# A change to a kernel

A Trainium2 kernel in Tile for eight cores. Each change is traced through the code before it is run; then its result is given, and at the end why.

## The inputs

From the reference program:

~~~python
kernel_name = 'mk_xattn_seq_d2_seqx_r2_ea539b'
~~~

The reference program's inputs, by name, type and shape, before any split over the cores:

~~~text
x: bfloat16 [4, 1024, 512]
ctx_768: bfloat16 [4, 1024, 384]
L0_xattn_Wq: bfloat16 [512, 1024]
L0_xattn_Wk: bfloat16 [384, 1024]
L0_xattn_Wv: bfloat16 [384, 1024]
L0_xattn_Wo: bfloat16 [1024, 512]
L0_xattn_bo: bfloat16 [512]
L0_xattn_gamma: bfloat16 [512]
L0_xattn_beta: bfloat16 [512]
L1_xattn_norm_w: bfloat16 [512]
L1_xattn_wq: bfloat16 [512, 512]
L1_xattn_wkv: bfloat16 [384, 1024]
L1_xattn_wout: bfloat16 [512, 512]
~~~

## The kernel

This version passes the check below.

~~~python
import ml_dtypes
import numpy as np
from collections import deque
from contextlib import ExitStack
from concourse import bass, mybir
from concourse.libnrt import PhysicalAddress, logical_to_physical_core_id
from concourse.kernels.custom_comms.operand import get_peer_info
F32 = mybir.dt.float32
BF = mybir.dt.bfloat16
ALU = mybir.AluOpType
ACTF = mybir.ActivationFunctionType
AX = mybir.AxisListType
ET = mybir.EngineType
P = 128
SHIFT = 30.0
GROUPS = [list(range(8))]
def input_shard_spec():
    return {
        "x": (("core_a", "core_b"), "hbm", None),
        "ctx_768": (("core_a", "core_b"), "hbm", None),
    }
def _rope_tables():
    inv_freq = 1.0 / 10000.0 ** (np.arange(0, 32, 2, dtype=np.float32) / 32)
    t = np.arange(1024, dtype=np.float32)
    fr = np.einsum("i,j->ij", t, inv_freq).astype(np.float32)
    c, s = np.cos(fr), np.sin(fr)
    return np.ascontiguousarray(np.concatenate([c, c, -s, s], axis=-1).astype(ml_dtypes.bfloat16))
def _phys(arm, rank):
    base = arm.logical - arm.logical % 8
    phys = logical_to_physical_core_id(base + rank, arm.node_id_4)
    return PhysicalAddress.from_phys(phys, node_id=arm.node_id_4)
def _peer(arm, sender, rank):
    return get_peer_info(sender, _phys(arm, rank))
def kernel(tc, ins, outs):
    nc = tc.nc
    out = outs[0]
    pid = nc.sync.partition_id()
    half = pid % 2
    x_d = ins["x"].rearrange("a t d -> (a t) d")
    ctx_d = ins["ctx_768"].rearrange("a t d -> (a t) d")
    rope = nc.inline_tensor(_rope_tables(), name="rope_tab")
    ident_d = nc.inline_tensor(np.eye(128).astype(ml_dtypes.bfloat16), name="ident_tab")
    with ExitStack() as es:
        sb = es.enter_context(tc.tile_pool(name="sb", bufs=1))
        wk2 = es.enter_context(tc.tile_pool(name="wk2", bufs=2))
        pP = es.enter_context(tc.tile_pool(name="pP", bufs=6))
        psS = es.enter_context(tc.psum_pool(name="psS", bufs=3))
        psA = es.enter_context(tc.psum_pool(name="psA", bufs=1))
        psM = es.enter_context(tc.psum_pool(name="psM", bufs=1))
        mhalf = sb.tile([P, 16], F32, name="mhalf")
        nc.gpsimd.memset(mhalf[:], -0.5)
        ident = sb.tile([P, P], BF, name="ident")
        gb = sb.tile([P, 8], F32, name="gb")
        gam, bet = gb[:, 0:4], gb[:, 4:8]
        nw = sb.tile([P, 4], F32, name="nw")
        bo = sb.tile([P, 512], BF, name="bo")
        x_sb = sb.tile([P, 4, 512], BF, name="x_sb")
        ctx_sb = sb.tile([P, 4, 384], BF, name="ctx_sb")
        wk_sb = sb.tile([P, 3, 1024], BF, name="wk_sb")
        wq_sb = sb.tile([P, 4, 1024], BF, name="wq_sb", tag="wq")
        wv_sb = sb.tile([P, 3, 1024], BF, name="wv_sb")
        wo_sb = sb.tile([P, 8, 512], BF, name="wo_sb")
        w1q_sb = sb.tile([P, 4, 512], BF, name="w1q_sb")
        w1kv_sb = sb.tile([P, 3, 1024], BF, name="w1kv_sb")
        w1o_sb = sb.tile([P, 4, 512], BF, name="w1o_sb")
        rtab = sb.tile([P, 4, 4, 16], BF, name="rtab")
        x_r = x_d[:, :].rearrange("(n p) d -> p n d", p=P)
        ctx_r = ctx_d[:, :].rearrange("(n p) d -> p n d", p=P)
        wk_r = ins["L0_xattn_Wk"].rearrange("(k p) n -> p k n", p=P)
        wq_r = ins["L0_xattn_Wq"].rearrange("(k p) n -> p k n", p=P)
        wv_r = ins["L0_xattn_Wv"].rearrange("(k p) n -> p k n", p=P)
        small = sb.tile([P, 12], BF, name="small")
        nc.sync.dma_start(x_sb[:, 0:2, :], x_r[:, 0:2, :])
        nc.scalar.dma_start(ident[:], ident_d[:, :])
        nc.scalar.dma_start(ctx_sb[:], ctx_r)
        with nc.allow_non_contiguous_dma(reason="small"):
            nc.sync.dma_start(small[:, 0:4], ins["L0_xattn_gamma"].rearrange("(k p) -> p k", p=P))
            nc.sync.dma_start(small[:, 4:8], ins["L0_xattn_beta"].rearrange("(k p) -> p k", p=P))
        nc.sync.dma_start(wk_sb[:, :, 0:256], wk_r[:, :, 0:256])
        nc.scalar.dma_start(wq_sb[:, :, 0:256], wq_r[:, :, 0:256])
        nc.sync.dma_start(wv_sb[:, :, 0:512], wv_r[:, :, 0:512])
        nc.sync.dma_start(wk_sb[:, :, 256:1024], wk_r[:, :, 256:1024])
        nc.sync.dma_start(wq_sb[:, :, 256:1024], wq_r[:, :, 256:1024])
        nc.sync.dma_start(x_sb[:, 2:4, :], x_r[:, 2:4, :])
        nc.sync.dma_start(wv_sb[:, :, 512:1024], wv_r[:, :, 512:1024])
        with nc.allow_non_contiguous_dma(reason="small"):
            nc.sync.dma_start(small[:, 8:12], ins["L1_xattn_norm_w"].rearrange("(k p) -> p k", p=P))
        nc.sync.dma_start(bo[:], ins["L0_xattn_bo"].rearrange("(o n) -> o n", o=1).broadcast_to([P, 512]))
        nc.sync.dma_start(rtab[:].rearrange("p n a b -> p n (a b)"),
                          rope[bass.ds(half * 512, 512), :].rearrange("(n p) c -> p n c", p=P))
        nc.sync.dma_start(w1kv_sb[:], ins["L1_xattn_wkv"].rearrange("(k p) n -> p k n", p=P))
        nc.sync.dma_start(wo_sb[:], ins["L0_xattn_Wo"].rearrange("(k p) n -> p k n", p=P))
        nc.sync.dma_start(w1q_sb[:], ins["L1_xattn_wq"].rearrange("(k p) n -> p k n", p=P))
        nc.sync.dma_start(w1o_sb[:], ins["L1_xattn_wout"].rearrange("(k p) n -> p k n", p=P))
        KN, VN = 4 * 512, 4 * 8 * 65
        ctxT = sb.tile([P, 3, 512], BF, name="ctxT")
        hT = sb.tile([P, 4, 512], BF, name="hT", tag="hT")
        KVo = [sb.tile([P, KN + VN], BF, name=f"KVo{g}") for g in range(2)]
        KVr = [sb.tile([P, KN + VN], BF, name=f"KVr{g}") for g in range(2)]
        QT = sb.tile([P, 8, 512], BF, name="QT")
        part = sb.tile([P, 8, 260], F32, name="part", tag="part")
        O = sb.tile([P, 4, 1024], BF, name="O", tag="O")
        OT = sb.tile([P, 8, 512], BF, name="OT", tag="OT")
        x1 = sb.tile([P, 4, 512], F32, name="x1")
        K1N, V1N = 4 * 512, 4 * 16 * 33
        KV1o = sb.tile([P, K1N + V1N], BF, name="KV1o")
        KV1r = sb.tile([P, K1N + V1N], BF, name="KV1r")
        Q1z = sb.tile([P, 4, 4, 2, 128], BF, name="Q1z")
        q1t = sb.tile([P, 4, 2, 512], BF, name="q1t")
        k1n = sb.tile([P, 4, 512], BF, name="k1n", tag="k1n")
        R0 = sb.tile([P, 16, 4], F32, name="R0")
        R1 = sb.tile([P, 4, 16], F32, name="R1")
        def kt_ap(t, g, p4):
            return t[g][:, p4 * 512:(p4 + 1) * 512]
        def v_ap(t, g):
            return t[g][:, KN:KN + VN].rearrange("p (k h d) -> p k h d", k=4, d=65)
        def v1_ap(t):
            return t[:, K1N:K1N + V1N].rearrange("p (k h d) -> p k h d", k=4, d=33)
        for g in range(2):
            nc.vector.memset(v_ap(KVo, g)[:, :, :, 64:65], 1.0)
        nc.vector.memset(v1_ap(KV1o)[:, :, :, 32:33], 1.0)
        def ring(name, shape, dt):
            return psS.tile(shape, dt, name=name, tag="S")
        def mbank(name, shape, dt):
            return psM.tile(shape, dt, name=name, tag="M")
        def ecopy(eng, dst, src):
            if eng == "a":
                nc.scalar.copy(dst, src)
            else:
                nc.vector.tensor_copy(dst, src)
        st = sb.tile([P, 4, 6], F32, name="st")
        mv = sb.tile([P, 4, 2], F32, name="mv")
        rstd = sb.tile([P, 4], F32, name="rstd")
        xh = sb.tile([P, 4, 512], BF, name="xh", tag="xh")
        def layernorm(b):
            for n in (2 * b, 2 * b + 1):
                nc.vector.bn_stats(st[:, n, :], x_sb[:, n, :])
                nc.vector.bn_aggr(mv[:, n, :], st[:, n, :])
            sl = slice(2 * b, 2 * b + 2)
            nc.vector.tensor_scalar(rstd[:, sl], mv[:, sl, 1], 1e-5, None, ALU.add)
            nc.gpsimd.tensor_tensor(rstd[:, sl], rstd[:, sl], mhalf[:, 0:2], ALU.pow)
            for n in (2 * b, 2 * b + 1):
                nc.vector.tensor_scalar(xh[:, n, :], x_sb[:, n, :], mv[:, n, 0:1], rstd[:, n:n + 1],
                                        ALU.subtract, ALU.mult)
        man = tc.manual_schedule(engines={ET.PE, ET.Activation, ET.DVE, ET.Pool})
        man.__enter__()
        warm = sb.tile([P, 512], BF, name="warm", tag="raw0")
        nc.vector.memset(warm[:], 0.0)
        wps = ring("warm", [P, 512], F32)
        for _ in range(9):
            nc.tensor.matmul(wps[:], lhsT=warm[:, 0:P], rhs=warm[:], start=True, stop=True)
        layernorm(0)
        nc.gpsimd.tensor_copy(gb[:], small[:, 0:8])
        def t_ctx():
            pa = ring("tp", [P, 1024], BF)
            pb = ring("tp", [P, 512], BF)
            for k in range(3):
                for n in range(4):
                    t, c = (pa, k * 4 + n) if k < 2 else (pb, n)
                    nc.tensor.transpose(t[:, c * P:(c + 1) * P], ctx_sb[:, n, k * P:(k + 1) * P], ident[:])
            nc.scalar.copy(ctxT[:, 0:2, :].rearrange("p k c -> p (k c)"), pa[:])
            nc.scalar.copy(ctxT[:, 2, :], pb[:])
        def h_evac(b, k, src, e):
            o = hT[:, k, b * 256:(b + 1) * 256]
            if e == "a":
                nc.scalar.activation(o, src, ACTF.Identity, bias=bet[:, k:k + 1], scale=gam[:, k:k + 1])
            else:
                nc.vector.tensor_scalar(o, src, gam[:, k:k + 1], bet[:, k:k + 1], ALU.mult, ALU.add)
        def t_h0():
            ps = [ring("tp", [P, 512], BF) for _ in range(2)]
            for n in range(2):
                for k in range(4):
                    nc.tensor.transpose(ps[k % 2][:, (k // 2) * 256 + n * P:(k // 2) * 256 + (n + 1) * P],
                                        xh[:, n, k * P:(k + 1) * P], ident[:])
            for k in range(4):
                h_evac(0, k, ps[k % 2][:, (k // 2) * 256:(k // 2 + 1) * 256], "va"[k % 2])
        def t_h1():
            ps = mbank("tp", [P, 1024], BF)
            for k in range(4):
                for n in range(2):
                    nc.tensor.transpose(ps[:, (k * 2 + n) * P:(k * 2 + n + 1) * P],
                                        xh[:, 2 + n, k * P:(k + 1) * P], ident[:])
            for k in range(4):
                h_evac(1, k, ps[:, k * 256:(k + 1) * 256], "v")
            yield 0
        def q_proj(b, p0, np_, e, al=mbank):
            ps = al("qp", [P, np_, 256], F32)
            for i in range(np_):
                p = p0 + i
                for k in range(4):
                    nc.tensor.matmul(ps[:, i, :], lhsT=wq_sb[:, k, p * P:(p + 1) * P],
                                     rhs=hT[:, k, b * 256:(b + 1) * 256], start=(k == 0), stop=(k == 3))
                if i < np_ - 1:
                    yield 1
            ecopy(e, QT[:, p0:p0 + np_, b * 256:(b + 1) * 256], ps[:])
            yield 0
        def k_proj(p0, np_, e, al=mbank):
            ps = al("kp", [P, np_, 512], F32)
            for i in range(np_):
                p = p0 + i
                for k in range(3):
                    nc.tensor.matmul(ps[:, i, :], lhsT=wk_sb[:, k, p * P:(p + 1) * P],
                                     rhs=ctxT[:, k, :], start=(k == 0), stop=(k == 2))
                if i < np_ - 1:
                    yield 1
            o = (p0 % 4) * 512
            ecopy(e, KVo[p0 // 4][:, o:o + 512 * np_], ps[:].rearrange("p a c -> p (a c)"))
            yield 0
        def v_proj(kt0, g, e):
            ps = ring("vp", [P, 2, 512], F32)
            for i in range(2):
                kt = kt0 + i
                for k in range(3):
                    nc.tensor.matmul(ps[:, i, :], lhsT=ctxT[:, k, kt * P:(kt + 1) * P],
                                     rhs=wv_sb[:, k, g * 512:(g + 1) * 512], start=(k == 0), stop=(k == 2))
            ecopy(e, v_ap(KVo, g)[:, kt0:kt0 + 2, :, 0:64], ps[:].rearrange("p a (h d) -> p a h d", d=64))
            yield 0
        def ot_tr(b, g):
            ps = mbank("otp", [P, 4, 256], BF)
            for i in range(4):
                p = 4 * g + i
                for n in range(2):
                    nc.tensor.transpose(ps[:, i, n * P:(n + 1) * P], O[:, 2 * b + n, p * P:(p + 1) * P], ident[:])
            nc.vector.tensor_copy(OT[:, 4 * g:4 * g + 4, b * 256:(b + 1) * 256], ps[:])
            yield 0
        rst = sb.tile([P, 4, 6], F32, name="rst")
        rmv = sb.tile([P, 4, 2], F32, name="rmv")
        rr = sb.tile([P, 4], F32, name="rr")
        xn = sb.tile([P, 4, 512], BF, name="xn", tag="xh")
        xnT = sb.tile([P, 4, 512], BF, name="xnT")
        def wo_proj(q):
            ps = mbank("wo", [P, 512], F32)
            for p in range(8):
                nc.tensor.matmul(ps[:], lhsT=OT[:, p, q * P:(q + 1) * P], rhs=wo_sb[:, p, :],
                                 start=(p == 0), stop=(p == 7))
                if p % 2 and p < 7:
                    yield 1
            nc.vector.scalar_tensor_tensor(x1[:, q, :], ps[:], 0.125, x1[:, q, :], ALU.mult, ALU.add)
            def post():
                nc.vector.bn_stats(rst[:, q, :], x1[:, q, :])
                nc.vector.bn_aggr(rmv[:, q, :], rst[:, q, :])
                yield 1
                nc.vector.scalar_tensor_tensor(rr[:, q:q + 1], rmv[:, q, 0:1], rmv[:, q, 0:1], rmv[:, q, 1:2],
                                               ALU.mult, ALU.add)
                nc.vector.tensor_scalar(rr[:, q:q + 1], rr[:, q:q + 1], 1e-5, None, ALU.add)
                nc.gpsimd.tensor_tensor(rr[:, q:q + 1], rr[:, q:q + 1], mhalf[:, 0:1], ALU.pow)
                yield 2
                nc.vector.tensor_scalar(xn[:, q, :], x1[:, q, :], rr[:, q:q + 1], None, ALU.mult)
            vq.append([0, post()])
            yield 0
        def xn_tr(q):
            ps = mbank("tp", [P, 512], BF)
            for k in range(4):
                nc.tensor.transpose(ps[:, k * P:(k + 1) * P], xn[:, q, k * P:(k + 1) * P], ident[:])
            nc.vector.tensor_copy(xnT[:, :, q * P:(q + 1) * P], ps[:].rearrange("p (k c) -> p k c", k=4))
            yield 0
        vq = deque()
        def rope_norm(raw, tab, write, qscale):
            t1 = wk2.tile([P, 512], BF, name="t1", tag="t1")
            t2 = wk2.tile([P, 512], BF, name="t2", tag="t2")
            ss = wk2.tile([P, 16], F32, name="ss", tag="ss")
            rnb = wk2.tile([P, 16], BF, name="rnb", tag="rnb")
            r4 = raw[:].rearrange("p (h a d) -> p h a d", a=2, d=16)
            o4 = t2[:].rearrange("p (h a d) -> p h a d", a=2, d=16)
            cosb = tab[:, 0:2, :].rearrange("p a d -> p (a d)").unsqueeze(1).broadcast_to([P, 16, 32])
            nsb = tab[:, 2, :].unsqueeze(1).broadcast_to([P, 16, 16])
            psb = tab[:, 3, :].unsqueeze(1).broadcast_to([P, 16, 16])
            nc.vector.tensor_tensor(t1[:].rearrange("p (h d) -> p h d", d=32),
                                    raw[:].rearrange("p (h d) -> p h d", d=32), cosb, ALU.mult)
            nc.vector.tensor_tensor(o4[:, :, 0, :], r4[:, :, 1, :], nsb, ALU.mult)
            nc.vector.tensor_tensor(o4[:, :, 1, :], r4[:, :, 0, :], psb, ALU.mult)
            yield 1
            nc.vector.tensor_tensor(t1[:], t1[:], t2[:], ALU.add)
            nc.vector.tensor_tensor(t2[:], t1[:], t1[:], ALU.mult)
            yield 1
            nc.vector.tensor_reduce(ss[:], t2[:].rearrange("p (h d) -> p h d", d=32), AX.X, ALU.add)
            nc.vector.tensor_scalar(ss[:], ss[:], 1e-24, qscale, ALU.max, ALU.mult)
            nc.gpsimd.tensor_tensor(rnb[:], ss[:], mhalf[:], ALU.pow)
            yield 4
            write(t1, rnb)
        def k1_proj(kt, e):
            ps = ring("k1p", [P, 512], F32)
            for k in range(3):
                nc.tensor.matmul(ps[:], lhsT=ctxT[:, k, kt * P:(kt + 1) * P], rhs=w1kv_sb[:, k, 0:512],
                                 start=(k == 0), stop=(k == 2))
            def wr(t1, rnb):
                nc.vector.tensor_tensor(k1n[:, kt, :].rearrange("p (h d) -> p h d", d=32),
                                        t1[:].rearrange("p (h d) -> p h d", d=32),
                                        rnb[:].unsqueeze(2).broadcast_to([P, 16, 32]), ALU.mult)
            kv = wk2.tile([P, 512], BF, name="raw", tag="raw")
            ecopy(e, kv[:], ps[:])
            vq.append([0, rope_norm(kv, rtab[:, kt], wr, 1.0)])
            yield 0
        def v1_proj(kt, e):
            ps = mbank("v1p", [P, 512], F32)
            for k in range(3):
                nc.tensor.matmul(ps[:], lhsT=ctxT[:, k, kt * P:(kt + 1) * P], rhs=w1kv_sb[:, k, 512:1024],
                                 start=(k == 0), stop=(k == 2))
            ecopy(e, v1_ap(KV1o)[:, kt, :, 0:32], ps[:].rearrange("p (h d) -> p h d", d=32))
            yield 0
        def k1_tr(kt):
            ps = mbank("k1t", [P, 4, P], BF)
            for t in range(4):
                nc.tensor.transpose(ps[:, t, :], k1n[:, kt, t * P:(t + 1) * P], ident[:])
            nc.vector.tensor_copy(KV1o[:, 0:K1N].rearrange("p (t c) -> p t c", t=4)[:, :, kt * P:(kt + 1) * P], ps[:])
            yield 0
        def q1_proj(q):
            ps = mbank("q1p", [P, 512], F32)
            for k in range(4):
                nc.tensor.matmul(ps[:], lhsT=xnT[:, k, q * P:(q + 1) * P], rhs=w1q_sb[:, k, :],
                                 start=(k == 0), stop=(k == 3))
                if k == 1:
                    yield 1
            def wr(t1, rnb):
                for par in range(2):
                    nc.vector.tensor_tensor(
                        q1t[:, q, par, :].rearrange("p (h a d) -> p h a d", a=2, d=32)[:, :, par, :],
                        t1[:].rearrange("p (h a d) -> p h a d", a=2, d=32)[:, :, par, :],
                        rnb[:].rearrange("p (h a) -> p h a", a=2)[:, :, par].unsqueeze(2).broadcast_to([P, 8, 32]),
                        ALU.mult)
            raw = wk2.tile([P, 512], BF, name="raw", tag="raw")
            nc.vector.tensor_copy(raw[:], ps[:])
            vq.append([0, rope_norm(raw, rtab[:, q], wr, 1.0 / 32.0)])
            yield 0
        def q1_tr(q):
            ps = mbank("q1tp", [P, 1024], BF)
            for i in range(8):
                t, par = i // 2, i % 2
                nc.tensor.transpose(ps[:, i * P:(i + 1) * P], q1t[:, q, par, t * P:(t + 1) * P], ident[:])
            nc.vector.tensor_copy(Q1z[:, q].rearrange("p t a c -> p (t a c)"), ps[:])
            yield 0
        O1 = sb.tile([P, 4, 512], BF, name="O1", tag="k1n")
        O1T = sb.tile([P, 4, 512], BF, name="O1T")
        yb = sb.tile([P, 4, 512], BF, name="yb")
        evs = {}
        def o1_tr(q):
            ps = mbank("o1t", [P, 512], BF)
            for k in range(4):
                nc.tensor.transpose(ps[:, k * P:(k + 1) * P], O1[:, q, k * P:(k + 1) * P], ident[:])
            nc.vector.tensor_copy(O1T[:, :, q * P:(q + 1) * P], ps[:].rearrange("p (k c) -> p k c", k=4))
            yield 0
        def w1o_proj(q):
            ps = mbank("w1o", [P, 512], F32)
            for k in range(4):
                nc.tensor.matmul(ps[:], lhsT=O1T[:, k, q * P:(q + 1) * P], rhs=w1o_sb[:, k, :],
                                 start=(k == 0), stop=(k == 3))
                if k == 1:
                    yield 1
            nc.vector.tensor_tensor(yb[:, q, :], ps[:], x1[:, q, :], ALU.add)
            yield 0
        o5 = out.rearrange("b (h n p) d -> (b h) n p d", h=2, p=P)
        evs = {}
        def out_buf(q):
            evs[q] = sb.tile([P, 7, 512], BF, name=f"ev{q}", tag=("wq", "part", "OT", "O")[q])
            nc.gpsimd.memset(evs[q][:], 0.0)
        def send_out(q):
            ev = evs[q]
            nc.sync.dma_start(o5[0, q, :, :], yb[:, q, :])
            with tc.collective(replica_groups=GROUPS, shared_outs=[ev[:]], sems=1, stream=f"out{q}") as cc:
                for arm in tc.SwitchCoreId([ET.Pool], n=128):
                    r = arm.logical % 8
                    if r:
                        pr = _peer(arm, arm.pa, 0)
                        cc.remote_dma(ev[:, r - 1, :], yb[:, q, :], remote_sem=cc.sems[0], pid=pr.peer_pid,
                                      routing_id=pr.peer_routing_id, dma_engine_mask=pr.peer_dma_mask)
                    else:
                        cc.wait_entry_barrier(synchronizes=[])
                        inc = sum(bin(_peer(arm, _phys(arm, k), 0).peer_dma_mask).count("1") for k in range(1, 8))
                        cc.wait_inc(cc.sems[0], inc, acquire=[ev[:]])
            nc.sync.dma_start(o5[1:8, q, :, :].rearrange("r p d -> p r d"), ev[:])
        def pair_send(pieces, name):
            with tc.collective(replica_groups=GROUPS, shared_outs=[d[:] for d, _ in pieces],
                               sems=len(pieces), stream=name) as cc:
                for arm in tc.SwitchCoreId([ET.Pool], n=128):
                    pr = _peer(arm, arm.pa, (arm.logical % 8) ^ 1)
                    for (d, s), sem in zip(pieces, cc.sems):
                        cc.remote_dma(d[:], s[:], remote_sem=sem, pid=pr.peer_pid, routing_id=pr.peer_routing_id,
                                      dma_engine_mask=pr.peer_dma_mask)
                        cc.wait_inc(sem, bin(pr.peer_dma_mask).count("1"), acquire=[d[:]])
        def send_kv(g):
            pair_send([(KVr[g], KVo[g])], f"kv{g}")
        def send_kv1():
            pair_send([(KV1r, KV1o)], "l1")
        chunks = []
        for p in range(8):
            for kp in range(2):
                chunks.append(("A", 0, p, kp))
        for p in range(8):
            for kp in range(2, 4):
                chunks.append(("B", 0, p, kp))
        for p in range(8):
            for kp in range(4):
                chunks.append(("C", 1, p, kp))
        for q in range(4):
            for tp in range(2):
                for kt in range(8):
                    chunks.append(("D", q, tp, kt))
        n = len(chunks)
        st_S, st_P, acc = {}, {}, {}
        def src0(kt):
            return (KVo, kt) if kt < 4 else (KVr, kt - 4)
        def S(i):
            kind, b, u, kk = chunks[i]
            s = psS.tile([P, 2, 512], F32, name="S", tag="S")
            if kind != "D":
                for j in range(2):
                    T, kt = src0(2 * kk + j)
                    for h in range(2):
                        r = slice(64 * h, 64 * h + 64)
                        nc.tensor.matmul(s[:, h, j * 256:(j + 1) * 256],
                                         lhsT=kt_ap(T, u // 4, u % 4)[r, kt * P:(kt + 1) * P],
                                         rhs=QT[r, u, b * 256:(b + 1) * 256], start=True, stop=True,
                                         skip_group_check=True)
            else:
                T, kt = (KV1o, kk) if kk < 4 else (KV1r, kk - 4)
                for h in range(2):
                    r = slice(64 * h, 64 * h + 64)
                    for tt in range(2):
                        c = (2 * u + tt) * 512 + kt * P
                        nc.tensor.matmul(s[:, h, tt * 256:(tt + 1) * 256], lhsT=T[r, c:c + P],
                                         rhs=Q1z[r, b, 2 * u + tt].rearrange("p a c -> p (a c)"),
                                         start=True, stop=True, skip_group_check=True)
            st_S[i] = s
        def E(i):
            kind = chunks[i][0]
            pt = pP.tile([P, 2, 512], BF, name="Pt", tag="Pt")
            nc.scalar.activation(pt[:], st_S.pop(i)[:], ACTF.Exp, bias=(0.0 if kind == "D" else -SHIFT))
            st_P[i] = pt
        def A(i):
            kind, b, u, kk = chunks[i]
            pt = st_P.pop(i)
            if kind != "D":
                first, last = kk == (2 if kind == "B" else 0), kk == (1 if kind == "A" else 3)
                if first:
                    acc[0] = psA.tile([P, 512], F32, name="acc", tag="acc")
                a = acc[0]
                for j in range(2):
                    T, kt = src0(2 * kk + j)
                    for h in range(2):
                        for q in range(2):
                            o = (h * 2 + q) * 65
                            nc.tensor.matmul(a[:, o:o + 65],
                                             lhsT=pt[:, h, j * 256 + q * P:j * 256 + (q + 1) * P],
                                             rhs=v_ap(T, u // 4)[:, kt, 2 * (u % 4) + h, :],
                                             start=(first and j == 0 and h == 0 and q == 0),
                                             stop=(last and j == 1), skip_group_check=True)
                if last:
                    if kind == "A":
                        nc.vector.tensor_copy(part[:, u, :], a[:, 0:260])
                        return
                    t = a
                    if kind == "B":
                        t = wk2.tile([P, 260], F32, name="tot", tag="tot")
                        nc.vector.tensor_tensor(t[:], a[:, 0:260], part[:, u, :], ALU.add)
                    tv = t[:, 0:260].rearrange("p (h q d) -> p h q d", h=2, d=65)
                    rc = R0[:, 2 * u:2 * u + 2, 2 * b:2 * b + 2]
                    nc.vector.reciprocal(rc, tv[:, :, :, 64])
                    nc.vector.tensor_tensor(
                        O[:, 2 * b:2 * b + 2, u * P:(u + 1) * P].rearrange("p q (h d) -> p h q d", h=2),
                        tv[:, :, :, 0:64], rc.unsqueeze(3).broadcast_to([P, 2, 2, 64]), ALU.mult)
            else:
                if kk == 0:
                    acc[0] = psA.tile([P, 512], F32, name="acc", tag="acc")
                a = acc[0]
                T, kt = (KV1o, kk) if kk < 4 else (KV1r, kk - 4)
                for i in range(8):
                    tt, h, par = i // 4, (i // 2) % 2, i % 2
                    c = tt * 256 + par * P
                    nc.tensor.matmul(a[:, i * 33:(i + 1) * 33], lhsT=pt[:, h, c:c + P],
                                     rhs=v1_ap(T)[:, kt, 8 * u + i, :],
                                     start=(kk == 0 and i == 0), stop=(kk == 7), skip_group_check=True)
                if kk == 7:
                    tv = a[:, 0:264].rearrange("p (h d) -> p h d", d=33)
                    rc = R1[:, b, 8 * u:8 * u + 8]
                    nc.vector.reciprocal(rc, tv[:, :, 32])
                    nc.vector.tensor_tensor(
                        O1[:, b, u * 256:(u + 1) * 256].rearrange("p (h d) -> p h d", d=32),
                        tv[:, :, 0:32], rc.unsqueeze(2).broadcast_to([P, 8, 32]), ALU.mult)
        def run(g):
            if g is not None:
                for _ in g:
                    pass
        def x1_init(q):
            nc.gpsimd.tensor_tensor(x1[:, q, :], x_sb[:, q, :], bo[:], ALU.add)
        def w1q_scale(k):
            nc.gpsimd.tensor_scalar(w1q_sb[:, k, :], w1q_sb[:, k, :], nw[:, k:k + 1], 0.0, ALU.mult, ALU.add)
        def q1t_zero():
            nc.gpsimd.tensor_copy(nw[:], small[:, 8:12])
            nc.gpsimd.memset(q1t[:], 0.0)
        slots = {}
        def at(slot, fn, *a, step=0, q=1):
            slots.setdefault(slot, []).append((fn, a, step, q))
        at(0, v_proj, 2, 0, "a", q=0)
        at(0, k_proj, 2, 1, "v")
        at(1, q_proj, 0, 2, 2, "v", ring, q=0)
        at(1, layernorm, 1)
        at(2, k_proj, 3, 1, "v")
        at(3, v_proj, 0, 1, "a", q=0)
        at(3, q1t_zero)
        at(4, k_proj, 4, 1, "v")
        at(5, q_proj, 0, 4, 2, "v", ring, q=0)
        at(5, send_kv, 0)
        at(6, k_proj, 5, 1, "v")
        at(7, v_proj, 2, 1, "a", q=0)
        at(8, k_proj, 6, 1, "v")
        at(9, q_proj, 0, 6, 2, "v", ring, q=0)
        at(10, k_proj, 7, 1, "v")
        at(11, t_h1)
        at(12, send_kv, 1)
        for i in range(4):
            at(12 + 4 * i, k1_proj, i, "v", q=0)
            at(13 + 4 * i, v1_proj, i, "a")
            at(14 + 4 * i, q_proj, 1, 2 * i, 2, "a", ring, q=0)
            at((13, 18, 22, 26)[i], x1_init, i)
            at(28 + 2 * i, w1q_scale, i)
            at((23, 27, 31, 34)[i], k1_tr, i)
        at(34, send_kv1)
        at(29, ot_tr, 0, 0)
        at(35, ot_tr, 0, 1)
        at(36, wo_proj, 0, step=1)
        at(40, wo_proj, 1, step=1)
        at(46, xn_tr, 0)
        at(47, q1_proj, 0, step=1)
        at(49, xn_tr, 1)
        at(50, q1_proj, 1, step=1)
        at(53, ot_tr, 1, 0)
        at(57, q1_tr, 0)
        at(61, q1_tr, 1)
        at(65, ot_tr, 1, 1)
        at(67, wo_proj, 2, step=2)
        at(75, wo_proj, 3, step=2)
        at(82, xn_tr, 2)
        at(83, q1_proj, 2, step=2)
        at(80, out_buf, 0)
        at(86, o1_tr, 0)
        at(87, w1o_proj, 0, step=2)
        at(90, send_out, 0)
        at(91, xn_tr, 3)
        at(93, q1_tr, 2)
        at(95, q1_proj, 3, step=2)
        at(92, out_buf, 1)
        at(99, o1_tr, 1)
        at(101, w1o_proj, 1, step=2)
        at(104, send_out, 1)
        at(107, q1_tr, 3)
        at(108, out_buf, 2)
        at(110, out_buf, 3)
        at(115, o1_tr, 2)
        at(117, w1o_proj, 2, step=2)
        at(120, send_out, 2)
        queues = deque(), deque()
        def bg(slot):
            for fn, a, step, q in slots.pop(slot, ()):
                queues[q].append([fn, a, step, slot])
            for run_q in queues:
                while run_q and run_q[0][3] <= slot:
                    it = run_q[0]
                    if it[0] is not None:
                        it[1], it[0] = it[0](*it[1]), None
                    while it[1] is not None and next(it[1], 0):
                        if it[2]:
                            it[3] = slot + it[2]
                            break
                    else:
                        run_q.popleft()
            for job in vq:
                if job[0] <= slot:
                    w = next(job[1], 0)
                    job[0] = slot + w
                    if not w:
                        vq.remove(job)
                    break
        t_ctx()
        t_h0()
        run(k_proj(0, 1, "a"))
        run(q_proj(0, 0, 1, "v", ring))
        S(0)
        E(0)
        S(1)
        E(1)
        run(k_proj(1, 1, "a"))
        run(q_proj(0, 1, 1, "v", ring))
        run(v_proj(0, 0, "v"))
        nper = n // 2
        for m in range(nper):
            for j in (2 * m + 2, 2 * m + 3):
                if j < n:
                    S(j)
                    E(j)
            bg(2 * m)
            for j in (2 * m, 2 * m + 1):
                A(j)
            bg(2 * m + 1)
        assert not slots and not any(queues) and not vq
        run(o1_tr(3))
        run(w1o_proj(3))
        send_out(3)
        man.__exit__(None, None, None)
~~~

## The check

Each version is built for the chip and then run in the instruction-level simulator with its race detector on. The run must end, and the outputs must be finite and agree with the reference within bounds. A version can fail by a data race, a semaphore race, a deadlock, NaN or inf, wrong values, a read of memory that it has not written, or a refusal by the build. The simulator fills memory that was never written with NaN and refuses most reads of bytes that still belong to an earlier tile. Tile gives a tile its slot at its first write; tiles of one tag take their slots in the order in which the code first writes them, while other ready work may be reordered; a deadlock over slots is found when the kernel is built.

## Change 1, to the kernel above

~~~diff
--- before.py
+++ after.py
@@ -246,7 +246,7 @@
                 nc.gpsimd.tensor_tensor(rr[:, q:q + 1], rr[:, q:q + 1], mhalf[:, 0:1], ALU.pow)
                 yield 2
                 nc.vector.tensor_scalar(xn[:, q, :], x1[:, q, :], rr[:, q:q + 1], None, ALU.mult)
-            vq.append([0, post()])
+            vq.append([0, post(), ("xn", q)])
             yield 0
         def xn_tr(q):
             ps = mbank("tp", [P, 512], BF)
@@ -254,6 +254,7 @@
                 nc.tensor.transpose(ps[:, k * P:(k + 1) * P], xn[:, q, k * P:(k + 1) * P], ident[:])
             nc.vector.tensor_copy(xnT[:, :, q * P:(q + 1) * P], ps[:].rearrange("p (k c) -> p k c", k=4))
             yield 0
+        done = set()
         vq = deque()
         def rope_norm(raw, tab, write, qscale):
             t1 = wk2.tile([P, 512], BF, name="t1", tag="t1")
@@ -289,7 +290,7 @@
                                         rnb[:].unsqueeze(2).broadcast_to([P, 16, 32]), ALU.mult)
             kv = wk2.tile([P, 512], BF, name="raw", tag="raw")
             ecopy(e, kv[:], ps[:])
-            vq.append([0, rope_norm(kv, rtab[:, kt], wr, 1.0)])
+            vq.append([0, rope_norm(kv, rtab[:, kt], wr, 1.0), ("k1", kt)])
             yield 0
         def v1_proj(kt, e):
             ps = mbank("v1p", [P, 512], F32)
@@ -320,7 +321,7 @@
                         ALU.mult)
             raw = wk2.tile([P, 512], BF, name="raw", tag="raw")
             nc.vector.tensor_copy(raw[:], ps[:])
-            vq.append([0, rope_norm(raw, rtab[:, q], wr, 1.0 / 32.0)])
+            vq.append([0, rope_norm(raw, rtab[:, q], wr, 1.0 / 32.0), ("q1", q)])
             yield 0
         def q1_tr(q):
             ps = mbank("q1tp", [P, 1024], BF)
@@ -348,26 +349,46 @@
                     yield 1
             nc.vector.tensor_tensor(yb[:, q, :], ps[:], x1[:, q, :], ALU.add)
             yield 0
+        last = {}
+        def last_part(u, tr):
+            for k in (2 * u, 2 * u + 1):
+                nc.tensor.transpose(tr[:, (k % 2) * P:(k % 2 + 1) * P], O1[:, 3, k * P:(k + 1) * P], ident[:])
+            nc.vector.tensor_copy(O1T[:, 2 * u:2 * u + 2, 384:512], tr[:].rearrange("p (k c) -> p k c", k=2))
+        def last_mm(u, c):
+            for k in (2 * u, 2 * u + 1):
+                nc.tensor.matmul(last["ps"][:, c], lhsT=O1T[:, k, 384:512], rhs=w1o_sb[:, k, c],
+                                 start=(u == 0 and k == 0 and c.start == 0), stop=(k == 3), skip_group_check=True)
+        halves = slice(0, 256), slice(256, 512)
+        def last_head():
+            last_part(0, ring("o1t", [P, 256], BF))
+            last["ps"] = mbank("w1o", [P, 512], F32)
+            last_mm(0, slice(0, 512))
+        def last_tail():
+            last_part(1, ring("o1t", [P, 256], BF))
+            for i, c in enumerate(halves):
+                last_mm(1, c)
+                nc.vector.tensor_tensor(yb[:, 3, c], last["ps"][:, c], x1[:, 3, c], ALU.add)
+                send_out(3, c, i)
         o5 = out.rearrange("b (h n p) d -> (b h) n p d", h=2, p=P)
         evs = {}
         def out_buf(q):
             evs[q] = sb.tile([P, 7, 512], BF, name=f"ev{q}", tag=("wq", "part", "OT", "O")[q])
             nc.gpsimd.memset(evs[q][:], 0.0)
-        def send_out(q):
-            ev = evs[q]
-            nc.sync.dma_start(o5[0, q, :, :], yb[:, q, :])
-            with tc.collective(replica_groups=GROUPS, shared_outs=[ev[:]], sems=1, stream=f"out{q}") as cc:
+        def send_out(q, c=slice(0, 512), part=0):
+            ev = evs[q][:, :, c]
+            nc.sync.dma_start(o5[0, q, :, c], yb[:, q, c])
+            with tc.collective(replica_groups=GROUPS, shared_outs=[ev], sems=1, stream=f"out{q}{part}") as cc:
                 for arm in tc.SwitchCoreId([ET.Pool], n=128):
                     r = arm.logical % 8
                     if r:
                         pr = _peer(arm, arm.pa, 0)
-                        cc.remote_dma(ev[:, r - 1, :], yb[:, q, :], remote_sem=cc.sems[0], pid=pr.peer_pid,
+                        cc.remote_dma(ev[:, r - 1, :], yb[:, q, c], remote_sem=cc.sems[0], pid=pr.peer_pid,
                                       routing_id=pr.peer_routing_id, dma_engine_mask=pr.peer_dma_mask)
                     else:
                         cc.wait_entry_barrier(synchronizes=[])
                         inc = sum(bin(_peer(arm, _phys(arm, k), 0).peer_dma_mask).count("1") for k in range(1, 8))
-                        cc.wait_inc(cc.sems[0], inc, acquire=[ev[:]])
-            nc.sync.dma_start(o5[1:8, q, :, :].rearrange("r p d -> p r d"), ev[:])
+                        cc.wait_inc(cc.sems[0], inc, acquire=[ev])
+            nc.sync.dma_start(o5[1:8, q, :, c].rearrange("r p d -> p r d"), ev)
         def pair_send(pieces, name):
             with tc.collective(replica_groups=GROUPS, shared_outs=[d[:] for d, _ in pieces],
                                sems=len(pieces), stream=name) as cc:
@@ -492,62 +513,76 @@
             slots.setdefault(slot, []).append((fn, a, step, q))
         at(0, v_proj, 2, 0, "a", q=0)
         at(0, k_proj, 2, 1, "v")
-        at(1, q_proj, 0, 2, 2, "v", ring, q=0)
+        at(0, q_proj, 0, 2, 2, "v", ring, q=0)
         at(1, layernorm, 1)
         at(2, k_proj, 3, 1, "v")
         at(3, v_proj, 0, 1, "a", q=0)
         at(3, q1t_zero)
         at(4, k_proj, 4, 1, "v")
-        at(5, q_proj, 0, 4, 2, "v", ring, q=0)
-        at(5, send_kv, 0)
+        at(4, q_proj, 0, 4, 2, "v", ring, q=0)
+        at(4, send_kv, 0)
         at(6, k_proj, 5, 1, "v")
         at(7, v_proj, 2, 1, "a", q=0)
         at(8, k_proj, 6, 1, "v")
-        at(9, q_proj, 0, 6, 2, "v", ring, q=0)
+        at(8, q_proj, 0, 6, 2, "v", ring, q=0)
         at(10, k_proj, 7, 1, "v")
         at(11, t_h1)
-        at(12, send_kv, 1)
+        at(12, k1_proj, 0, "v", q=0)
+        at(13, send_kv, 1)
+        at(15, v1_proj, 0, "a")
+        at(16, k1_proj, 1, "v", q=0)
+        at(19, v1_proj, 1, "a")
+        at(20, q_proj, 1, 0, 2, "a", ring, q=0)
+        at(22, k1_proj, 2, "v", q=0)
+        at(24, k1_tr, 0)
+        at(25, v1_proj, 2, "a")
+        at(26, k1_proj, 3, "v", q=0)
+        at(29, ot_tr, 0, 0)
+        at(30, q_proj, 1, 2, 2, "a", ring, q=0)
+        at(31, k1_tr, 1)
+        at(33, ot_tr, 0, 1)
+        at(34, wo_proj, 0, step=1)
+        at(39, v1_proj, 3, "a")
+        at(40, k1_tr, 2)
+        at(41, k1_tr, 3)
+        at(41, send_kv1)
+        at(42, q_proj, 1, 4, 2, "a", ring, q=0)
+        at(43, xn_tr, 0)
+        at(44, q1_proj, 0, step=1)
+        at(48, q_proj, 1, 6, 2, "a", ring, q=0)
+        at(49, ot_tr, 1, 0)
+        at(50, wo_proj, 1, step=1)
+        at(57, q1_tr, 0)
+        at(58, xn_tr, 1)
+        at(59, q1_proj, 1, step=1)
+        at(65, ot_tr, 1, 1)
+        at(67, wo_proj, 2, step=1)
+        at(71, q1_tr, 1)
+        at(72, wo_proj, 3, step=1)
+        at(77, xn_tr, 2)
+        at(78, q1_proj, 2, step=2)
+        at(80, out_buf, 0)
+        at(81, xn_tr, 3)
+        at(82, o1_tr, 0)
+        at(83, w1o_proj, 0, step=2)
+        at(86, send_out, 0)
+        at(87, q1_proj, 3, step=2)
+        at(88, out_buf, 1)
+        at(91, q1_tr, 2)
+        at(98, o1_tr, 1)
+        at(99, w1o_proj, 1, step=2)
+        at(102, send_out, 1)
+        at(103, q1_tr, 3)
+        at(104, out_buf, 2)
+        at(106, out_buf, 3)
+        at(114, o1_tr, 2)
+        at(115, w1o_proj, 2, step=2)
+        at(118, send_out, 2)
+        at(121, last_head)
         for i in range(4):
-            at(12 + 4 * i, k1_proj, i, "v", q=0)
-            at(13 + 4 * i, v1_proj, i, "a")
-            at(14 + 4 * i, q_proj, 1, 2 * i, 2, "a", ring, q=0)
             at((13, 18, 22, 26)[i], x1_init, i)
-            at(28 + 2 * i, w1q_scale, i)
-            at((23, 27, 31, 34)[i], k1_tr, i)
-        at(34, send_kv1)
-        at(29, ot_tr, 0, 0)
-        at(35, ot_tr, 0, 1)
-        at(36, wo_proj, 0, step=1)
-        at(40, wo_proj, 1, step=1)
-        at(46, xn_tr, 0)
-        at(47, q1_proj, 0, step=1)
-        at(49, xn_tr, 1)
-        at(50, q1_proj, 1, step=1)
-        at(53, ot_tr, 1, 0)
-        at(57, q1_tr, 0)
-        at(61, q1_tr, 1)
-        at(65, ot_tr, 1, 1)
-        at(67, wo_proj, 2, step=2)
-        at(75, wo_proj, 3, step=2)
-        at(82, xn_tr, 2)
-        at(83, q1_proj, 2, step=2)
-        at(80, out_buf, 0)
-        at(86, o1_tr, 0)
-        at(87, w1o_proj, 0, step=2)
-        at(90, send_out, 0)
-        at(91, xn_tr, 3)
-        at(93, q1_tr, 2)
-        at(95, q1_proj, 3, step=2)
-        at(92, out_buf, 1)
-        at(99, o1_tr, 1)
-        at(101, w1o_proj, 1, step=2)
-        at(104, send_out, 1)
-        at(107, q1_tr, 3)
-        at(108, out_buf, 2)
-        at(110, out_buf, 3)
-        at(115, o1_tr, 2)
-        at(117, w1o_proj, 2, step=2)
-        at(120, send_out, 2)
+            at(29 + 2 * i, w1q_scale, i)
+        needs = {k1_tr: "k1", q1_tr: "q1", xn_tr: "xn"}
         queues = deque(), deque()
         def bg(slot):
             for fn, a, step, q in slots.pop(slot, ()):
@@ -555,6 +590,8 @@
             for run_q in queues:
                 while run_q and run_q[0][3] <= slot:
                     it = run_q[0]
+                    if it[0] in needs and (needs[it[0]], it[1][0]) not in done:
+                        break
                     if it[0] is not None:
                         it[1], it[0] = it[0](*it[1]), None
                     while it[1] is not None and next(it[1], 0):
@@ -563,12 +600,16 @@
                             break
                     else:
                         run_q.popleft()
+            j = slot + 1
+            if slot % 2 == 0 and (j < 32 or (j < 64 and j % 4 == 3) or j % 8 == 7):
+                return
             for job in vq:
                 if job[0] <= slot:
                     w = next(job[1], 0)
                     job[0] = slot + w
                     if not w:
                         vq.remove(job)
+                        done.add(job[2])
                     break
         t_ctx()
         t_h0()
@@ -592,7 +633,5 @@
                 A(j)
             bg(2 * m + 1)
         assert not slots and not any(queues) and not vq
-        run(o1_tr(3))
-        run(w1o_proj(3))
-        send_out(3)
+        last_tail()
         man.__exit__(None, None, None)
~~~

### Trace

1. Hunks in order.
 - `vq` entries gain a third element, a key: ("xn", q), ("k1", kt) or ("q1", q). A set `done` appears.
 - `last_part`, `last_mm`, `last_head` and `last_tail` replace the final `o1_tr(3)`/`w1o_proj(3)`. They touch two S-ring tiles [P,256] BF, the one M bank, `O1`, `O1T` and `yb`.
 - `send_out(q, c, part)` works on a column slice of `ev`, with streams `out{q}{part}`.
 - The slot table is rewritten.
 - `bg` gates `k1_tr`, `q1_tr` and `xn_tr` on `done`, and skips the `vq` step on some even slots.

2. Chunk numbers. A takes 0-15, B 16-31, C 32-63, D 64-127, so `n` is 128 and slots run 0-127. S(j) for even j is emitted before `bg(j-2)`; A(j) for odd j is emitted between `bg(j-1)` and `bg(j)`.

3. Are the early operands emitted before their readers?
 - QT pairs 2-3 at slot 0 meet S(4), which precedes bg(2). Pairs 4-5 at slot 4 meet S(8), before bg(6). Pairs 6-7 at slot 8 meet S(12), before bg(10).
 - `k_proj` 7 at slot 10 meets S(14), before bg(12).
 - `send_kv(0)` at slot 4 has K pairs 2 and 3 from slots 0 and 2, and all of V from the prologue and slot 0.
 - `send_kv(1)` at 13 follows `k_proj` 7 and `v_proj(2, 1)` at 7. KVr[1] is first read by S(24), before bg(22).
 - Half-1 QT: slots 20, 30, 42 and 48 meet S(32), S(40), S(48) and S(56), which precede bg(30), bg(38), bg(46) and bg(54). `t_h1` at 11 supplies hT.

 All are in time. Queue 0 holds no gated function, so nothing delays it.

4. Does the slower `vq` leave a gated transpose too late? By hand: even slots through 30 are skipped, then slots with slot%4==2 up to 62, then slot%8==6.
 - k1_0, pushed at 12: steps at 13, 15, 17 (next at 21), done at 21.
 - k1_1, pushed at 16: 19, 23, 25, done at 29.
 - k1_2, pushed at 22: 27, 31, 32, done at 36.
 - k1_3, pushed at 26: 33, 35, 37, done at 41.
 - `k1_tr(0)` at 24, `k1_tr(1)` at 31 and `k1_tr(2)` at 40 pass. `k1_tr(3)` at 41 is held, because queues run before `vq` in a slot, and runs at 42 with `send_kv1`. KV1r is first read by S(68), before bg(66).

5. The q1 path, where a late Q1z write would mean an unwritten read.
 - `wo_proj(0)` occupies 34-37. xn0 steps at 39, 40 and 43. `xn_tr(0)` is held at 43 and runs at 44 with `q1_proj(0)`, which ends at 45.
 - q1_0 steps at 45, 47, 48 and 52. `q1_tr(0)` runs at 57; S(64) precedes bg(62).
 - `wo_proj(1)` is 50-53. xn1 steps at 53, 55 and 57; `xn_tr(1)` runs at 58; `q1_proj(1)` at 59-60. q1_1 steps at 60, 61, 63 and 67. `q1_tr(1)` runs at 71; S(80) precedes bg(78).
 - `wo_proj(2)` is 67-70: xn2 at 71, 72, 74. `wo_proj(3)` is 72-75: xn3 at 75, 76, 79. `q1_proj(2)` runs at 78 and 80; q1_2 at 80, 81, 82, then 87 because 86 is skipped. `q1_tr(2)` runs at 91; S(96) precedes bg(94).
 - `q1_proj(3)` runs at 87 and 89; q1_3 at 89, 90, 91 and 95. `q1_tr(3)` runs at 103; S(112) precedes bg(110).

 Every deadline is met, the tightest by two or three slots. `vq` is empty after 95, so the assert holds.

6. Could the two-slot `wk2` tags form a cycle on DVE, with a third `raw` or `t1` written before the first one's last reader is emitted?
 - The third `raw` (slot 22) follows k1_0's reads at 13. The fourth (26) follows k1_1's at 19. The fifth, of q1_0 (45), follows k1_2's at 27.
 - The third `t1` (27) follows k1_0's end at 21; the fourth (33) follows k1_1's end at 29. Later q1 jobs do not overlap one another.

 No cycle. Posts use no `wk2` tile.

7. Does the single M bank stay unshared? After the prologue, its users all sit in queue 1, a FIFO whose paused head blocks the rest. Queue-0 projections name `ring` or use it internally. `last_head` is the last queue-1 entry, so `last["ps"]`, held from 121 to the tail, is followed by no other M tile; `last_part(1, ...)` takes an S slot. `last_head` returns None, so the inner while does not run and its else pops it.

8. Other order changes.
 - `ot_tr` at 29, 33, 49 and 65 follows A(23), A(31), A(47) and A(63). `o1_tr` at 82, 98 and 114 follows A(79), A(95) and A(111).
 - `x1_init` ends at 26, before `wo_proj(0)` at 34. `w1q_scale(3)` waits behind `wo_proj(0)` and runs at 37, before 44.
 - O1 takes k1n's slot at A(71), after `k1_tr(3)` at 42.
 - ev0 at 80 follows the last wq read at 48. ev2 at 104 follows the last OT read at 75. ev3 at 106 follows `ot_tr(1, 1)` at 65.

9. Is O1 row 3 complete when `last_part` reads it? Columns 0:256 come from A(119), before bg(121). Columns 256:512 come from A(127), before the tail. The copy of [P,256] viewed as (2,128) matches `O1T[:, 2*u:2*u+2, 384:512]`.

10. Does the split accumulation keep its sum? u=0, k=0 writes all 512 columns with start; k=1 adds. The tail's k=2,3 add to each half with start False, since u is 1. The Trainium skill's PSUM page says a matmul without `first_mm` adds where the bit is set; the first matmul set every column, and no later start touches this bank. Values survive.

11. Do the second half's matmuls collide with DVE reading the first half? They share one bank, and the PSUM page warns that disjoint columns still collide. Both accesses are to one Tile tensor, `last["ps"]`, and Tile orders any same-bank pair of two engines within a tensor. PE waits for the add, and the add waits for the k=3 matmul of its half. The DVE operands are one PSUM input and one SBUF input, which is legal.

12. The two collectives on ev3. `evs[q][:, :, c]` covers columns 0:256 or 256:512 of seven rows, disjoint bytes. `out_buf(3)` cleared the whole tile earlier on Pool, and each collective names its own half in `shared_outs`. Each has its own semaphore; core 0 waits for the mask bits of seven senders, and each sender issues one DMA per stream. Streams `out30` and `out31` are distinct from `out00`, `out10` and `out20`. The output DMA reads exactly the `ev` it acquired. Could Pool block in a ring? Core 0 waits for part 0 from peers whose part 0 needs no part-1 data, so the waits resolve in order. How the builder issues ready signals is not printed.

13. `send_out(0)` at 86 now precedes q1_3's Pool `pow` at 91. Core 0's Pool may wait there on peers, but those sends depend on the peers' own D work and on pair exchanges already emitted at 42. No cycle.

14. Weighing: no fault was found. The riskiest new access is the DVE read of half 0 of `last["ps"]` beside the PE writes of half 1, closed by Tile's same-bank ordering within one tensor. Next is the half-tile collective, closed by disjoint `c` slices with separate semaphores. The forecast is a pass.

Verdict before the run: it passes the check (chance of passing: 84 in 100).

### Result

The version passed the check.

## Why change 1 passed

A near version produced NaN or inf:

~~~text
concourse.bass_interp.WorkerFailure: Worker process crashed during simulation: 1 (exit code 1), 2 (exit code 1), 3 (exit code 1), 4 (exit code 1), 5 (exit code 1), 6 (exit code 1), 7 (exit code 1), 8 (exit code 1)
Worker 1 raised bass_rust.NonfiniteError: k1t_1776 has 65536 nan elements, 100%
(The other workers' errors are in this exception's `raised`, and on stderr.)
~~~

From that version to this one:

~~~diff
--- before.py
+++ after.py
@@ -247,5 +247,5 @@
                 yield 2
                 nc.vector.tensor_scalar(xn[:, q, :], x1[:, q, :], rr[:, q:q + 1], None, ALU.mult)
-            vq.append([0, post()])
+            vq.append([0, post(), ("xn", q)])
             yield 0
         def xn_tr(q):
@@ -255,4 +255,5 @@
             nc.vector.tensor_copy(xnT[:, :, q * P:(q + 1) * P], ps[:].rearrange("p (k c) -> p k c", k=4))
             yield 0
+        done = set()
         vq = deque()
         def rope_norm(raw, tab, write, qscale):
@@ -290,5 +291,5 @@
             kv = wk2.tile([P, 512], BF, name="raw", tag="raw")
             ecopy(e, kv[:], ps[:])
-            vq.append([0, rope_norm(kv, rtab[:, kt], wr, 1.0)])
+            vq.append([0, rope_norm(kv, rtab[:, kt], wr, 1.0), ("k1", kt)])
             yield 0
         def v1_proj(kt, e):
@@ -321,5 +322,5 @@
             raw = wk2.tile([P, 512], BF, name="raw", tag="raw")
             nc.vector.tensor_copy(raw[:], ps[:])
-            vq.append([0, rope_norm(raw, rtab[:, q], wr, 1.0 / 32.0)])
+            vq.append([0, rope_norm(raw, rtab[:, q], wr, 1.0 / 32.0), ("q1", q)])
             yield 0
         def q1_tr(q):
@@ -582,4 +583,5 @@
             at((13, 18, 22, 26)[i], x1_init, i)
             at(29 + 2 * i, w1q_scale, i)
+        needs = {k1_tr: "k1", q1_tr: "q1", xn_tr: "xn"}
         queues = deque(), deque()
         def bg(slot):
@@ -589,4 +591,6 @@
                 while run_q and run_q[0][3] <= slot:
                     it = run_q[0]
+                    if it[0] in needs and (needs[it[0]], it[1][0]) not in done:
+                        break
                     if it[0] is not None:
                         it[1], it[0] = it[0](*it[1]), None
@@ -606,4 +610,5 @@
                     if not w:
                         vq.remove(job)
+                        done.add(job[2])
                     break
         t_ctx()
~~~

The place most easily broken is the reordering of `vq` work against the transposes that read it. `bg` runs both queues before it takes one `vq` step, and the new `return` skips that step on many even slots.

By hand, the `rope_norm` job of `k1_proj(3)` makes its last step, the write of `k1n[:, 3, :]`, at slot 41. `at(41, k1_tr, 3)` reaches its queue in the same slot, ahead of that step. Without the gate the transposes are therefore traced before the write, and read a part of `k1n` that nothing has written.

The near version, which lacks the gate, stopped with "k1t_1776 has 65536 nan elements, 100%". A `k1t` tile is [128, 4, 128], which is 65536 elements, so a whole tile was NaN. The message gives no `kt`, but only 3 is left: jobs 0, 1 and 2 end at 21, 29 and 36, before slots 24, 31 and 40.

Here `if it[0] in needs and (needs[it[0]], it[1][0]) not in done: break` holds `k1_tr(3)` until `done.add(job[2])` at slot 41. It runs at 42, with `send_kv1` after it, before S(68) reads `KV1r`. The gate also holds `xn_tr(0)` from 43 to 44. The rule that a transpose must be traced after its source's write comes from the code; the NaN fill comes from the check.

On a chip. No chip run of this version is shown, and a pass in the simulator leaves that open.

The trace in hindsight. The forecast was right. Step 4 decided it: "`k1_tr(3)` at 41 is held, because queues run before `vq` in a slot, and runs at 42"; the recount agrees. Step 5 finds the same tie for `xn_tr(0)`.

Step 13 is false where it gives "Core 0's Pool may wait there on peers" as the effect of the count: `cc.wait_inc` here executes nothing and holds no engine; later accesses to the acquired `ev` wait. Step 12's ring question, "Core 0 waits for part 0 from peers", rests on the same reading. What `wait_entry_barrier` executes is not printed, so step 12's remark that the issue of ready signals is not printed stands. Step 13's "now precedes" is also wrong as a change: in the version before, `send_out(0)` at 90 already came ahead of q1_3's `pow`, at 99 by hand.

The pass settles, in the simulator, the shared bank of `last_mm` and the two half-tile collectives.

To carry over. When a kernel traces producers from a throttled job list and consumers from fixed slots, compute the slot of each producer's last step and check that the consumer comes later, including which list runs first within one slot.
